# A change to a kernel

A Trainium2 kernel in raw Bass. Each change is traced through the code before it is run; then its result is given, and at the end why.

## The inputs

From the reference program:

~~~python
kernel_name = 'mk_perceiver_d1_seqx_r4_f0b60f'
~~~

The reference program's inputs, by name, type and shape:

~~~text
x: float32 [64, 32, 256]
ctx_768: float32 [64, 257, 192]
L0_xattn_Wq: float32 [256, 256]
L0_xattn_bq: float32 [256]
L0_xattn_Wk: float32 [192, 256]
L0_xattn_bk: float32 [256]
L0_xattn_Wv: float32 [192, 256]
L0_xattn_bv: float32 [256]
L0_xattn_Wo: float32 [256, 256]
L0_xattn_bo: float32 [256]
L0_attn_Wr: float32 [256, 2]
L0_attn_br: float32 [2]
L0_attn_step_bias: float32 [3]
L0_attn_ln1_g: float32 [256]
L0_attn_ln1_b: float32 [256]
L0_attn_ln2_g: float32 [256]
L0_attn_ln2_b: float32 [256]
L0_attn_ls1: float32 [256]
L0_attn_ls2: float32 [256]
L0_attn_Wqkv: float32 [256, 768]
L0_attn_Wout: float32 [256, 256]
L0_attn_Wgate: float32 [256, 256]
L0_attn_Win_ssm: float32 [256, 512]
L0_attn_conv_w: float32 [256, 1, 4]
L0_attn_conv_b: float32 [256]
L0_attn_Wout_ssm: float32 [256, 256]
L0_attn_Wg: float32 [256, 8]
L0_attn_W1: float32 [8, 256, 512]
L0_attn_W2: float32 [8, 512, 256]
L0_attn_W3: float32 [8, 256, 512]
L0_ffn_Wr: float32 [256, 8]
L0_ffn_br: float32 [8]
L0_ffn_W1: float32 [8, 256, 1024]
L0_ffn_b1: float32 [8, 1024]
L0_ffn_W2: float32 [8, 1024, 256]
L0_ffn_b2: float32 [8, 256]
~~~

## The kernel

This version passes the check below. Parts that the changes do not touch are left out, as marked.

~~~python
from contextlib import ExitStack
import numpy as np
import concourse.bass as bass
from concourse import mybir
F32 = mybir.dt.float32
I32 = mybir.dt.int32
U32 = mybir.dt.uint32
F32R = mybir.dt.float32r
ALU = mybir.AluOpType
ACT = mybir.ActivationFunctionType
AXX = mybir.AxisListType.X
P = 128
B, L, D = 64, 32, 256
S, DC = 257, 192
H, HD = 16, 16
N = B * L
T = N // P
SE = S + 1
G = 4
# ... lines 20 to 22 left out
class Mem:
    def __init__(self, nc, st, clear=False):
        self.nc, self.st, self.sems = nc, st, []
        if clear:
            st.callback(self.clear)
    def clear(self):
        self.nc.clear_and_free_semaphores(self.sems)
        self.nc.all_engine_barrier()
    def sb(self, name, shape, dt=F32):
        return self.st.enter_context(self.nc.sbuf_tensor(name, shape, dt))
    def ps(self, name, shape, dt=F32):
        return self.st.enter_context(self.nc.psum_tensor(name, shape, dt))
    def sem(self, name):
        self.sems.append(self.nc.alloc_semaphore(name))
        return self.sems[-1]
class Early:
    def __init__(self, mem, pre):
        self.mem, self.pre, self.loads, self.tensors = mem, pre, [], {}
        self.loaded = mem.sem(pre + "loaded")
# ... lines 42 to 45 left out
        self.total = 16 * len(self.loads)
    def load(self, sp):
        for dst, src in self.loads:
            sp.dma_start(dst, src).then_inc(self.loaded, 16)
# ... lines 50 to 89 left out
def query_phase(nc, io, xs, qs, finite, o, xw, csum, eps, load_early):
    with ExitStack() as st:
        p = Mem(nc, st)
        ident = p.sb("qa_ident", [P, P])
# ... lines 94 to 103 left out
        tp = p.ps("qa_tp", [P, 2, 2, 4 * P])
# ... lines 105 to 120 left out
        def _(sp):
            for c in range(4):
                sp.dma_start(xs[:, 4 * c:4 * c + 4, :],
                             io["x"].rearrange("(t p) d -> p t d", p=P)[:, 4 * c:4 * c + 4, :]).then_inc(x_loaded[c], 16)
                if c == 1:
                    sp.dma_start(ident[:], io["c_ident"]).then_inc(w_loaded, 16)
# ... lines 127 to 132 left out
        def _(pool):
# ... lines 134 to 140 left out
            pool.wait_ge(xw.loaded, xw.total)
# ... lines 142 to 154 left out
        def _(dve):
            HT = T // 2
            def measure(c):
                dve.wait_ge(x_loaded[c], 16)
                for t in range(4 * c, 4 * c + 4):
                    dve.bn_stats(stats[:, t, :], xs[:, t, :]).then_inc(stats_ready, 1)
# ... lines 161 to 185 left out
            def store_turned(c):
                if c >= 2:
                    dve.wait_ge(qp_ready, 2 * c - 2)
                for k in range(2):
                    dve.wait_ge(tp_ready, 2 * c + k + 1)
                    dve.tensor_copy(xnT[:, c % 2, k, :], tp[:, c % 2, k, :]).then_inc(xnT_ready, 1)
# ... lines 192 to 212 left out
        def _(act):
# ... lines 214 to 220 left out
            for c in range(4):
                if c == 1:
                    act.wait_ge(xw.loaded, xw.total)
# ... lines 224 to 227 left out
                if c == 2:
# ... lines 229 to 232 left out
                    for b in range(2):
                        for k in range(2):
                            act.activation(o["cs"][:, b, 0, k, 0:S], o["ctx"][:, 0, k, b, :], ACT.Copy,
                                           accum_out=csum[:, k, b:b + 1]).then_inc(o["ch_ready"], 1)
# ... lines 237 to 264 left out
        return p.sems
def cross_attention_weights(io, m):
# ... lines 267 to 270 left out
    for name, shape in (("bk", [P, 2]), ("c_ident", [P, P]), ("c_istack", [P, L]), ("c_mask4s", [P, 4]),
                        ("c_mask64", [P, 64])):
        w.add(name, shape, (whole, io[name]))
    w.add("c_maskj", [B, 4, D], (whole, io["c_maskj"]))
    w.add("bv", [P, 2], (whole, io["bv"]))
    w.add("bo", [P, D], (whole, io["bo"].partition_broadcast(P)))
# ... lines 277 to 283 stand in the diff
        wk, wv, bk, bo, cl = w["Wk"], w["Wv"], w["bk"], w["bo"], w["ctx_last"]
        ident, istack, mask64, maskj = w["c_ident"], w["c_istack"], w["c_mask64"], w["c_maskj"]
        wks, wvs, ctx, cs, v, qbd = [o[n] for n in ("wks", "wvs", "ctx", "cs", "v", "qbd")]
# ... lines 287 to 289 left out
        mx = p.sb("xa_mx", [P, 2, G])
        nm = p.sb("xa_nm", [P, 2, G])
        pr = p.sb("xa_pr", [P, 2, G, S])
        pT = p.sb("xa_pT", [P, 2, G, 2, P])
        plast = p.sb("xa_plast", [P, 2, G])
        total = p.sb("xa_total", [P, 2, G])
        rinv = p.sb("xa_rinv", [P, 2, G])
        om = p.sb("xa_om", [P, 2, D])
        tl = p.sb("xa_tl", [P, D])
# ... lines 299 to 305 stand in the diff
        xs_ready = p.sem("xa_xs_ready")
        eps_set = o["eps_set"]
# ... lines 308 to 316 left out
        kl_ready = p.sem("xa_kl_ready")
# ... lines 318 to 322 left out
        v_ready = p.sem("xa_v_ready")
        q_ready = o["q_ready"]
        s_ready = p.sem("xa_s_ready")
        clip_ready = p.sem("xa_clip_ready")
        mean_ready = p.sem("xa_mean_ready")
        mean_stored = p.sem("xa_mean_stored")
# ... lines 329 to 336 left out
        om_ready = p.sem("xa_om_ready")
        tl_ready = p.sem("xa_tl_ready")
        ol_ready = p.sem("xa_ol_ready")
# ... lines 340 to 345 stand in the diff
                step(b, b % 2, b // 2 % 2)
        def static(b):
            return isinstance(b, int)
        @block.sync
        def _(sp):
            def load_last(b, slot):
                sp.dma_start(vb[:, slot, :], vlx[bass.ds(b, 1), :, :].rearrange("b j d -> (b j) d").unsqueeze(1)
                             .to_broadcast([4, L, D])).then_inc(vb_loaded[slot], 16)
            sp.wait_ge(vl_ready, 1)
            sp.dma_start(vlx, vl[:]).then_inc(vlx_written, 16)
# ... lines 356 to 368 left out
        def _(pe):
            pe.wait_ge(w.loaded, w.total)
            def project_k(b, par, h):
                if h == 0:
                    pe.wait_ge(cr_ready, b + 1)
                    pe.wait_ge(kl_ready, b * 2)
                else:
                    pe.wait_ge(v_ready, b)
# ... lines 377 to 383 left out
            def project_v(b, par):
                pe.wait_ge(kl_ready, b * 2 + 1)
# ... lines 386 to 394 left out
            def scores(b, par):
                pe.wait_ge(q_ready, b * 2 + 2)
                for h in range(2):
                    pe.wait_ge(kl_ready, b * 2 + h + 1)
                    if not (static(b) and b == 0):
                        pe.wait_ge(clip_ready, b * 4 + (2 * h - 2))
                    for n, (a, c) in enumerate(((0, 0), (0, 1), (1, 0))):
                        for j in range(2):
                            rows = slice(64 * j, 64 * j + 64)
# ... lines 404 to 406 left out
            def turn(b, par, h):
                pe.wait_ge(exp_ready, b * 4 + (2 * h + 2))
                pe.wait_ge(pT_ready, b * 2 + h)
                for g in (2 * h, 2 * h + 1):
                    for t in range(2):
                        c = (2 * (g % 2) + t) * P
                        mm = pe.transpose(ptp[:, c:c + P], pr[:, par, g, P * t:P * t + P], ident[:])
                mm.then_inc(ptp_ready, 1)
            def values(b, par, vs, h):
                pe.wait_ge(pT_ready, b * 2 + (h + 1))
                for g in (2 * h, 2 * h + 1):
                    for t in range(2):
                        for j in range(2):
                            mm = pe.matmul(ob[64 * j:64 * j + 64, 33 * g:33 * g + 33], pT[:, par, g, t, 64 * j:64 * j + 64],
                                           v[:, vs, t, g, j, :], start=(g == 0 and t == 0),
                                           stop=(g == G - 1 and t == 1), skip_group_check=True)
                if h == 1:
                    mm.then_inc(o_ready, 1)
            def turn_output(b, par):
                pe.wait_ge(on_ready, b + 1)
                pe.wait_ge(oT_stored, b)
                for h in range(2):
                    for c in (0, 64):
# ... lines 430 to 441 stand in the diff
                    project_k(b + 2, par, 0)
                if not static(b) or b >= 1:
                    turn(b - 1, 1 - par, 1)
# ... lines 445 to 454 left out
            pe.matmul(ptp[0:B, 0:D], cl[:, 0, :], wv[:, 0, :], start=True, stop=False)
            pe.matmul(ptp[0:B, 0:D], cl[0:64, 1, :], wv[0:64, 1, :], start=False, stop=True).then_inc(vlp_ready, 1)
            project_v(0, 0)
# ... lines 458 to 473 stand in the diff
            def queries(b, par):
                if not (static(b) and b < 2):
                    pool.wait_ge(s_ready, b * 2 - 2)
                spread_queries(pool, o, w, qs, b, par)
            def groups(a):
                return a.rearrange("p (g c) -> p g c", g=G)
            def spread(a):
                return a.unsqueeze(2).to_broadcast([P, G, 64])
# ... lines 482 to 501 left out
            def step(b, par, slot):
# ... lines 503 to 513 left out
                if b < 4 or b >= B - 4:
                    c = b if b < 4 else b - B + 8
                    x = xs[:, T // 8 * c:T // 8 * c + T // 8, :]
                    pool.tensor_tensor(x, x, bo[:].unsqueeze(1).to_broadcast([P, T // 8, D]), ALU.add).then_inc(xs_ready, 1)
# ... lines 518 to 524 left out
        def _(act):
            act.wait_ge(w.loaded, w.total)
# ... lines 527 to 532 left out
            def high_context(b, par, slot):
# ... lines 534 to 539 left out
                for k in range(2):
                    act.activation(cs[:, par, 0, k, 0:S], ctx[:, slot, k, par, :], ACT.Copy,
                                   accum_out=csum[:, k, bass.ds(b, 1)]).then_inc(ch_ready, 1)
# ... lines 543 to 547 left out
            def store_v(b, par, vs):
# ... lines 549 to 551 left out
                act.activation(v[:, vs, :, :, :, 0:32].rearrange("p t g j c -> p (t g j) c"),
                               kvp[:, par, :].rearrange("p (n c) -> p n c", c=32), ACT.Copy).then_inc(v_ready, 1)
# ... lines 554 to 570 left out
        def _(dve):
            dve.wait_ge(w.loaded, w.total)
            def rest_k(b, par, h):
                dve.wait_ge(kh_ready, b * 2 + h + 1)
                dve.scalar_tensor_tensor(out=kT[:, par, 1, h, :], in0=kvp[:, (par + h) % 2, 0:SE], scalar=bk[:, h:h + 1],
                                         in1=kT[:, par, 0, h, :], op0=ALU.add, op1=ALU.subtract,
                                         accum_out=finite[:, bass.ds(b * 2 + h, 1)]).then_inc(kl_ready, 1)
            def clip(b, par, h):
# ... lines 579 to 583 left out
                for g in (2 * h, 2 * h + 1):
                    dve.tensor_scalar(pr[:, par, g, :], sc[:, g, 0:S], CLAMP, None, ALU.min, ALU.min,
                                      accum_out=mx[:, par, g:g + 1]).then_inc(clip_ready, 1)
            def bounds(b, par):
                dve.wait_ge(clip_ready, b * 4 + 4)
# ... lines 589 to 591 left out
            def store_probabilities(b, par, h):
                dve.wait_ge(ptp_ready, b * 2 + h + 1)
                dve.tensor_scalar(pT[:, par, 2 * h:2 * h + 2].rearrange("p g t c -> p (g t c)"), ptp[:], 1.0, None,
                                  ALU.min).then_inc(pT_ready, 1)
            def mask_output(b, par):
                dve.wait_ge(o_ready, b + 1)
                o = ob[:, 0:G * 33].rearrange("p (g c) -> p g c", g=G)
                dve.wait_ge(plast_ready, b + 1)
                if not (static(b) and b < 2):
                    dve.wait_ge(on_ready, b - 1)
                dve.tensor_tensor(total[:, par, :], o[:, :, 32], plast[:, par, :], ALU.add).then_inc(total_ready, 1)
                dve.tensor_tensor(om[:, par, :].rearrange("p (g j c) -> p g j c", g=G, j=2),
                                  o[:, :, 0:32].unsqueeze(2).to_broadcast([P, G, 2, 32]),
                                  mask64[:].rearrange("p (j c) -> p j c", j=2).unsqueeze(1).to_broadcast([P, G, 2, 32]),
                                  ALU.mult).then_inc(om_ready, 1)
            def invert(b, par):
                dve.wait_ge(total_ready, b + 1)
                if not (static(b) and b < 2):
                    dve.wait_ge(on_ready, b - 1)
                dve.reciprocal(rinv[:, par, :], total[:, par, :]).then_inc(rinv_ready, 1)
            def store_output(b):
                dve.wait_ge(oTp_ready, b + 1)
                if not (static(b) and b == B - 1):
                    dve.wait_ge(o_ready, b + 2)
                dve.tensor_tensor(oT[:, :, bass.ds(b * L, L)], ob[:, OT:OT + 2 * L].rearrange("p (h q) -> p h q", h=2),
                                  w["bv"][:].unsqueeze(2).to_broadcast([P, 2, L]), ALU.add).then_inc(oT_stored, 1)
            def step(b, par, slot):
# ... lines 619 to 623 left out
                if not static(b) or b >= 3:
                    store_output(b - 3)
                if not static(b) or b < B - 1:
                    rest_k(b + 1, 1 - par, 1)
                if not static(b) or b >= 1:
                    store_probabilities(b - 1, 1 - par, 0)
                bounds(b, par)
                if not static(b) or b >= 1:
                    store_probabilities(b - 1, 1 - par, 1)
# ... lines 633 to 635 left out
            rest_k(0, 0, 1)
            dve.wait_ge(vlp_ready, 1)
            dve.tensor_tensor(vl[:], ptp[0:B, 0:D].unsqueeze(1).to_broadcast([B, 4, D]), maskj[:],
# ... lines 639 to 658 stand in the diff
        "c_ident": np.eye(P, dtype=np.float32),
        "c_istack": (p[:, None] % L == np.arange(L)).astype(np.float32),
        "c_mask4s": -SCALE * (p[:, None] % 64 // HD == np.arange(4)).astype(np.float32),
        "c_mask64": (p[:, None] // L == np.arange(64) // HD).astype(np.float32),
        "c_mask4": (p[:, None] % 64 // HD == np.arange(4)).astype(np.float32),
        "c_onesr": np.ones((1, P), np.float32),
        "c_route": np.concatenate([
            (p[:, None] < p) - 1.0, np.ones((P, P)), np.tile(p % T != 0, (P, 1)), np.tile(np.arange(E), (P, 1)),
# ... lines 667 to 669 left out
        "one2": np.ones((P, 2), np.float32),
# ... lines 671 to 677 left out
class Link:
    def __init__(self, eng, sem, base=0):
        self.eng, self.sem, self.base, self.n = eng, sem, base, 0
    def __call__(self, ins):
        self.n += 1
        ins.then_inc(self.sem, 1)
        self.eng.wait_ge(self.sem, self.base + self.n)
# ... lines 685 to 687 left out
    link(dve.scalar_tensor_tensor(out=tmp, in0=tmp, scalar=-0.5, in1=ve, op0=ALU.mult, op1=ALU.mult))
    link(dve.scalar_tensor_tensor(out=rs, in0=tmp, scalar=1.5, in1=rs, op0=ALU.add, op1=ALU.mult))
def merge_weights(io, m):
    w = Early(m, "mw_")
    for name in ("g1", "b1"):
        w.add(name, [P, 2], (whole, io[name]))
# ... lines 694 to 706 stand in the diff
        ve = p.sb("mg_ve", [P, 2, T])
        rt = p.sb("mg_rt", [P, 2, T])
        rs = p.sb("mg_rs", [P, 2, T])
# ... lines 710 to 723 stand in the diff
        sqrt_ready = p.sem("mg_sqrt_ready")
        shift_ready = p.sem("mg_shift_ready")
        hd_ready = p.sem("mg_hd_ready")
        ha_ready = p.sem("mg_ha_ready")
        tp_ready = p.sem("mg_tp_ready")
        nT_stored = p.sem("mg_nT_stored")
        step = p.sem("mg_step")
# ... lines 731 to 737 stand in the diff
            return (0, 1, 2, 3) if i < 2 else (2, 3)
        def by_dve(i):
            return () if i < 2 else (0, 1)
        @block.sync
        def _(sp):
            for i in range(NG):
                sp.wait_ge(x1_ready, 2 * i + 2)
                sp.dma_start(base[:, GT * i:GT * i + GT, :], xs[:, GT * i:GT * i + GT, :]).then_inc(base_written[i], 16)
                if i == 0:
                    load_early(sp)
        @block.gpsimd
        def _(pool):
            for i in range(NG):
                pool.wait_ge(base_written[i], 16)
                if i == 0:
                    pool.wait_ge(xa_ready, XA)
                pool.wait_ge(xd_ready, GT * i + GT - XA)
                pool.dma_start(base[:, GT * i:GT * i + GT, :], xin[:, GT * i:GT * i + GT, :], accum_op=ALU.add
                               ).then_inc(base_added, 16)
        @block.tensor
        def _(pe):
# ... lines 759 to 771 stand in the diff
                pe.wait_ge(hd_ready, sum(len(by_dve(g)) for g in range(i + 1)))
                if i >= 2:
                    pe.wait_ge(nT_stored, 2 * i - 2)
                for k in range(2):
# ... lines 776 to 784 stand in the diff
        @block.vector
# ... lines 786 to 804 stand in the diff
                dve.wait_ge(x1_ready, s + 1)
                for t in (2 * s, 2 * s + 1):
                    dve.bn_stats(stats[:, t, :], xs[:, t, :]).then_inc(step, 1)
                    link.n += 1
            def scales(h):
# ... lines 810 to 818 left out
                refine(dve, link, ve[:, :, g], rt[:, :, g], rs[:, :, g], tmp[:, :, g])
                dve.scalar_tensor_tensor(out=shift[:, :, g], in0=mv[:, g, 0].unsqueeze(1).to_broadcast([P, 2, HT]), scalar=-1.0,
                                         in1=rs[:, :, g], op0=ALU.mult, op1=ALU.mult).then_inc(shift_ready, 1)
# ... lines 822 to 835 stand in the diff
                if s == 4:
                    scales(0)
            measure(NS2 - 1)
            scales(1)
            for i in (2, 3):
                for j in by_dve(i):
                    normalise(xh, 1, GT * i + j, hd_ready)
            for t in range(XA, T):
                normalise(xin, 0, t, xd_ready)
        @block.scalar
        def _(act):
# ... lines 847 to 850 left out
            def normalise(dst, a, t, ready):
                act.activation(dst[:, t, :], xs[:, t, :], ACT.Identity, bias=shift[:, a, t:t + 1],
                               scale=rs[:, a, t:t + 1]).then_inc(ready, 1)
            def store_turned(i):
                for k in range(2):
                    act.wait_ge(tp_ready, 2 * i + k + 1)
                    act.activation(nT[:, k, GT * P * i:GT * P * i + GT * P], tp[:, i % 2, k, :], ACT.Identity,
                                   bias=b1[:, k:k + 1], scale=g1[:, k:k + 1]).then_inc(nT_stored, 1)
            act.wait_ge(w.loaded, w.total)
            act.activation(first[:], g1[:, 0:1], ACT.Sqrt)
            root(0)
            act.wait_ge(shift_ready, 1)
            for i in (0, 1):
                for j in by_act(i):
                    normalise(xh, 1, GT * i + j, ha_ready)
            for t in range(XA):
                normalise(xin, 0, t, xa_ready)
# ... lines 868 to 870 left out
            for i in (2, 3):
                for j in by_act(i):
                    normalise(xh, 1, GT * i + j, ha_ready)
            for i in (1, 2, 3):
                store_turned(i)
        return p.sems
# ... lines 877 to 889 left out
def state_space_phase(nc, w, nT, xb_, sg, r_all, base_added, load_early, rc, aw, o, alpha, ws):
    with ExitStack() as st:
# ... lines 892 to 902 left out
        xb = p.ps("ss_xb", [P, 2, V2])
# ... lines 904 to 934 left out
        def _(pe):
            pe.wait_ge(w.loaded, w.total)
# ... lines 937 to 966 left out
        def _(pool):
            def step(s, par):
# ... lines 969 to 976 left out
                if s == 5:
                    pool.wait_ge(aw.loaded, aw.total)
# ... lines 979 to 981 left out
            pool.wait_ge(w.loaded, w.total)
            pool.tensor_tensor(wos[:], wos[:], ls1[:].unsqueeze(1).to_broadcast([P, 2, D]), ALU.mult).then_inc(wosl_ready, 1)
            steps(pool, step)
        @block.scalar
        def _(act):
            act.wait_ge(w.loaded, w.total)
            def step(s, par):
                act.wait_ge(x_ready, s + 1)
                act.wait_ge(conv, s * 8)
                act.activation(xp[:, :, :, 3:], xb[:].rearrange("p h (b q) -> p h b q", q=L), ACT.Copy).then_inc(x_stored, 1)
# ... lines 992 to 1003 left out
            act.wait_ge(rc.loaded, rc.total)
            for i in range(2):
                act.activation(halt[:, i, :], r_all[:, :, 1], ACT.Sigmoid,
                               bias=rc["step_bias"][:, i:i + 1]).then_inc(halt_ready, 1)
            act.activation(alpha[:], r_all[:, :, 0], ACT.Sigmoid).then_inc(alpha_ready, 1)
        @block.vector
        def _(dve):
            dve.wait_ge(w.loaded, w.total)
            dve.wait_ge(pad_ready, 1)
            def output(s, par):
                if isinstance(s, int) and s == 0:
                    dve.wait_ge(base_added, 16 * NG)
# ... lines 1016 to 1052 left out
        return p.sems
# ... lines 1054 to 1059 left out
    w.tensors.update(c_ident=rc["ident"], ls1=mw["ls1"])
# ... lines 1061 to 1063 left out
def self_attention_phase(nc, w, nT, sg, alpha, xb, stats, idle, ws, base, base_added, retired):
    with ExitStack() as st:
        p = Mem(nc, st, clear=True)
        p.sems += retired
        ident, mask4 = w["c_ident"], w["c_mask4"]
        wqk, wv, wout = w["Wqk2"], w["Wv2"], w["Wout2"]
# ... lines 1070 to 1077 left out
        oT = p.sb("sa_oT", [P, 2, P])
# ... lines 1079 to 1097 left out
        def placed(j, par):
            rows = slice(L * j, L * j + L)
# ... lines 1100 to 1102 left out
        def _(pe):
            pe.wait_ge(w.loaded, w.total)
            def step(t, par):
# ... lines 1106 to 1123 left out
                if there(t, 0):
                    for h in range(2):
                        for b in range(4):
                            for r in range(2):
                                rows = slice(64 * r, 64 * r + 64)
# ... lines 1129 to 1131 left out
                if there(t, -1):
# ... lines 1133 to 1142 left out
                    mm.then_inc(v_ready, 1)
                if there(t, 2):
                    pe.wait_ge(oT_stored, t - 1)
# ... lines 1146 to 1150 left out
                if there(t, 1):
# ... lines 1152 to 1154 left out
                    if there(t, 2):
                        pe.wait_ge(oT_stored, t - 1)
# ... lines 1157 to 1165 left out
        def _(pool):
            pool.wait_ge(w.loaded, w.total)
            for a in range(2):
                pool.memset(vbd[:, a], 0.0).then_inc(vbd_zeroed, 1)
            def step(t, par):
# ... lines 1171 to 1189 left out
                if isinstance(t, int) and t == T - 1:
                    pool.wait_ge(sg_ready, T - GT)
                    for i in range(NG - 1):
                        add_share(pool, base, sg, i).then_inc(base_added, 16)
            tiles(pool, step)
        @block.scalar
        def _(act):
# ... lines 1197 to 1206 left out
            def step(t, par):
                if there(t, 0):
                    act.wait_ge(v_ready, t + 1)
# ... lines 1210 to 1230 left out
        def _(dve):
            dve.wait_ge(w.loaded, w.total)
            def measure(c):
                dve.wait_ge(xb_ready, c + 1)
                dve.bn_stats(stats[:, bass.ds(c, 1), :].rearrange("p t c -> p (t c)"),
                             xb[:, bass.ds(c, 1), :].rearrange("p t c -> p (t c)")).then_inc(stats_ready, 1)
            dve.wait_ge(vbd_zeroed, 2)
            def step(t, par):
                if there(t, 0):
                    dve.wait_ge(s_ready, t + 1)
                    scores = sb_[:, :, 0:256].rearrange("p r (h k) -> p r h k", k=L)
                    dve.tensor_reduce(mx[:].rearrange("p (r h) -> p r h", r=2), scores, AXX, ALU.max).then_inc(mx_ready, 1)
# ... lines 1243 to 1248 left out
                if there(t, 0):
                    dve.wait_ge(exp_ready, t + 1)
                    dve.tensor_reduce(sm[:], es[:], AXX, ALU.add).then_inc(sm_ready, 1)
# ... lines 1252 to 1261 left out
                if there(t, 1):
# ... lines 1263 to 1265 left out
                    dve.tensor_copy(oT[:], otb[:, 0:2, :]).then_inc(oT_stored, 1)
                if there(t, -1):
                    dve.wait_ge(v_ready, t + 2)
# ... lines 1269 to 1274 left out
E = 8
# ... lines 1276 to 1318 left out
NG, GT = 4, T // 4
# ... lines 1320 to 1329 left out
def normalise_rows(act, xh, x, shift, rs, tiles, ready):
    for t in tiles:
        act.activation(xh[:, t, 0:D], x[:, t, :], ACT.Identity, bias=shift[:, t:t + 1], scale=rs[:, t:t + 1]).then_inc(ready, 1)
# ... lines 1333 to 1335 left out
def first_router_phase(nc, io, rc, eps, x, stats, rows, xh, lg, share, base, base_added, rs, shift, xd_ready, xa_ready, rows_written,
                       top, sel, sel_ready):
    with ExitStack() as st:
        p = Mem(nc, st)
        ident, gb, iota, ones, wg = rc["ident"], rc["gb"], rc["iota"], rc["ones"], rc["Wg"]
# ... lines 1341 to 1351 left out
        tp = p.ps("n_tp", [P, 2, 2, GT * P])
# ... lines 1353 to 1473 left out
def route_phase(nc, pre, rc, top, sel, sel_ready, weight, te, source, target, place_of, lg, capped, load, opening, early_work, scalar_work, gather,
                weight_ready=None, first=None):
    J, M2 = J2 if capped else J1, 2 * T
    with ExitStack() as st:
        p = Mem(nc, st)
        def sb(name, shape, dt=F32):
            return p.sb(pre + name, shape, dt)
        prefix, ones, reset, start, limit = [rc[n] for n in ("prefix", "ones", "reset", "first", "limit")]
# ... lines 1482 to 1493 left out
        copy_f, idle = sb("copy_f", [P, J]), sb("idle", [P, J])
# ... lines 1495 to 1639 left out
    return {"w13": w13, "w2": w2, **at, "x": m.sb("e1_x", [P, 2, D]),
            "x_loaded": [m.sem(f"e1_x_loaded{i}") for i in range(2)], "w1h_ready": m.sem("e1_w1h_ready"),
            "w3h_ready": m.sem("e1_w3h_ready"), "w3l_ready": m.sem("e1_w3l_ready")}
# ... lines 1643 to 1654 left out
def first_experts_phase(nc, rc, rows, base, shares, source, target, place_of, te, b, weight, lg, ws):
    with ExitStack() as st:
        p = Mem(nc, st)
        w13, w2, w1h, w3h, w13l = b["w13"], b["w2"], b["w1h"], b["w3h"], b["w13l"]
        x, x_loaded, w1h_ready, w3l_ready = b["x"], b["x_loaded"], b["w1h_ready"], b["w3l_ready"]
        w2s = p.sb("e1_w2s", [P, 2, 2, 4, D], F32R)
        ident, gb, ls2 = rc["ident"], rc["gb"], rc["ls2"]
# ... lines 1662 to 1879 left out
def second_router_phase(nc, io, rc, eps, base, x2, xh, xb, rs, shift, xh_ready, top, sel, sel_ready):
    with ExitStack() as st:
        p = Mem(nc, st)
        ident, iota, ones, raw, br = rc["ident"], rc["iota"], rc["ones"], rc["F_Wr"], rc["F_br"]
# ... lines 1884 to 1895 left out
        tp = p.ps("cr_tp", [P, 2, 2, GT * P])
# ... lines 1897 to 1913 left out
        def _(sp):
            for i in range(NG):
                sp.dma_start(x2[:, GT * i:GT * i + GT, :],
                             base[0:N, :].rearrange("(p t) d -> p t d", p=P)[:, GT * i:GT * i + GT, :]).then_inc(x2_loaded[i], 16)
# ... lines 1918 to 1921 left out
        def _(act):
# ... lines 1923 to 1928 left out
            def store_turned(i):
                if i >= 2:
                    act.wait_ge(lp_ready, i - 1)
                for k in range(2):
                    act.wait_ge(tp_ready, 2 * i + k + 1)
                    act.activation(xT[:, i % 2, k, :], tp[:, i % 2, k, :], ACT.Copy).then_inc(xT_ready, 1)
# ... lines 1935 to 1953 left out
        def _(pe):
# ... lines 1955 to 1971 left out
            def turn_logits(i):
                pe.wait_ge(lgT_ready, i + 1)
                pe.transpose(lq[:, i // 2, P * (i % 2):P * (i % 2) + P], lgT[:, i, :], ident[:]).then_inc(lq_ready, 1)
            pe.wait_ge(rc.loaded, rc.total)
# ... lines 1976 to 1993 left out
        def _(dve):
            link = Link(dve, step)
            dve.wait_ge(rc.loaded, rc.total)
# ... lines 1997 to 2055 left out
def second_experts_phase(nc, io, rc, rows, x2, source, target, first, b):
# ... lines 2057 to 2063 left out
    ident, b1 = rc["ident"], rc["F_b1"]
    with ExitStack() as st:
# ... lines 2066 to 2104 left out
        def _(sp):
            def load(e, par):
                sp.dma_start(b2[:, par, :], io["F_b2"][bass.ds(e, 1), :].partition_broadcast(P).rearrange("p a d -> p (a d)")).then_inc(b_loaded[par], 16)
# ... lines 2108 to 2173 left out
        def _(act):
# ... lines 2175 to 2193 left out
            def step(e, par):
                for f in range(M):
# ... lines 2196 to 2200 left out
                    act.activation(h[:, f % HB, :], hb[:, f % HB, :], ACT.Gelu,
                                   bias=b1[:, bass.ds(e, 1), f:f + 1].rearrange("p a b -> p (a b)")).then_inc(h_ready, 1)
# ... lines 2203 to 2212 left out
        def _(pool):
            def gather(e, par):
                for s in range(ST):
                    i = e * ST + s
                    gather_rows(pool, x[:, par, s, :], rows, source[:, i:i + 1]).then_inc(x_loaded[par], 16)
# ... lines 2218 to 2307 left out
def build_program(nc, io):
    with ExitStack() as st:
# ... lines 2310 to 2313 left out
        vlx = nc.dram_tensor("vlx", (B, 4, D), F32, kind="Internal").ap()
        base = nc.dram_tensor("base", (N + P, D), F32, kind="Internal").ap()
        w_loaded = m.sem("w_loaded")
        rows2_written = m.sem("rows2_written")
        base_written = [m.sem(f"base_written{i}") for i in range(NG)]
        base_added = m.sem("base_added")
# ... lines 2320 to 2331 left out
        xs = xs_oT[:, 0:T * D].rearrange("p (t d) -> p t d", d=D)
        oT = xs_oT[:, T * D:2 * T * D].rearrange("p (k n) -> p k n", k=2)
        xh2 = xs_oT[:, T * D:].rearrange("p (t d) -> p t d", d=D + 2)
        rc = routing_constants(io, m)
# ... lines 2336 to 2346 stand in the diff
                qs = m1.sb("qs", [P, 2, 2, N], F32R)
                xw = cross_attention_weights(io, m1)
# ... lines 2349 to 2355 stand in the diff
            xb = nT_xb[:, 1, :].rearrange("p (t d) -> p t d", d=D)
            at_w13 = next_place(nc)
            w13 = m0.sb("w13", [P, E * 4, F1])
            w2 = m0.sb("w2", [P, E * 4, D])
            def load_experts(sp):
                for e in range(E):
                    for c, name in enumerate(("W1", "W3")):
                        sp.dma_start(w13[:, 4 * e + 2 * c:4 * e + 2 * c + 2, :],
# ... lines 2364 to 2366 left out
            sg = oT[:].rearrange("p k (t c) -> p (k t) c", c=D)
            with ExitStack() as s2:
                m2 = Mem(nc, s2)
                aw = self_attention_weights(io, m2, rc, mw)
# ... lines 2371 to 2378 stand in the diff
            source1, target1 = m0.sb("source1", [P, J1], I32), m0.sb("target1", [P, J1], I32)
            place1 = m0.sb("place1", [P, J1], I32)
            e1 = first_experts_buffers(m0, w13, w2, (at_xs_oT, at_nT_xb, at_w13))
# ... lines 2382 to 2389 left out
            rs1, shift1 = m0.sb("rs1", [P, T]), m0.sb("shift1", [P, T])
            xd_ready, xa_ready = m0.sem("n_xd_ready"), m0.sem("n_xa_ready")
            rows1_written = [m0.sem(f"rows1_written{i}") for i in range(NG)]
            xh1 = xs
            def last_rows(act):
                normalise_rows(act, xh1, xb, shift1, rs1, range(2 * GT, T), xa_ready)
            def write_last_rows(sp):
                for i in (2, 3):
                    sp.wait_ge(xa_ready, GT * i)
# ... lines 2399 to 2413 left out
        def write_second_rows(sp):
            load_second_experts(sp, io, e2["w"], e2["w_loaded"], 0, 0)
            sp.wait_ge(weight2_ready, 1)
            for i in range(NG):
                sp.wait_ge(xh2_ready, GT * i + GT)
                sp.dma_start(rows2.rearrange("(p t) d -> p t d", p=P)[:, GT * i:GT * i + GT, :],
                             xh2[:, GT * i:GT * i + GT, :]).then_inc(rows2_written, 16)
# ... lines 2421 to 2455 left out
    io = {}
# ... lines 2457 to 2459 left out
        io[name] = nc.dram_tensor("in_" + name, v.shape, mybir.dt.from_np(v.dtype), kind="ExternalInput").ap()
# ... lines 2461 to 2464 left out
~~~

## The check

Each version is built for the chip and then run in the instruction-level simulator with its race detector on. The run must end, and the outputs must be finite and agree with the reference within bounds. A version can fail by a data race, a semaphore race, a deadlock, NaN or inf, wrong values, a read of memory that it has not written, or a refusal by the build. The simulator fills memory that was never written with NaN and refuses most reads of bytes that still belong to an earlier tile.

## Change 1, to the kernel above

~~~diff
--- before.py
+++ after.py
@@ -277,7 +277,22 @@
     w.add("ctx_last", [P, 2, B], (lambda t: t[:, 0, :], io["ctx_last"][0:P, :]),
           (lambda t: t[0:64, 1, :], io["ctx_last"][P:DC, :]))
     return w
-def cross_attention_phase(nc, io, w, xs, qs, oT, finite, csum, mean, vlx, o, load_late, retired):
+def guard_values(dve, oT, bad, mean, c, guarded):
+    n = CUT[c + 1] - CUT[c]
+    for h in range(2):
+        dve.copy_predicated(oT[:, h, P * CUT[c]:P * CUT[c + 1]].rearrange("p (b q) -> p b q", q=L),
+                            bad[:].unsqueeze(2).to_broadcast([P, 4 * n, L]),
+                            mean[:, h, 4 * CUT[c]:4 * CUT[c + 1]].unsqueeze(2).to_broadcast([P, 4 * n, L])
+                            ).then_inc(guarded, 1)
+def project_pair(pe, out, oT, wo, s):
+    for t in range(2):
+        for k in range(2):
+            mm = pe.matmul(out[:, t, :], oT[:, k, P * (2 * s + t):P * (2 * s + t) + P], wo[:, k, :],
+                           start=(k == 0), stop=(k == 1))
+    return mm
+CUT = (0, 2, 4, 8, 12, 16)
+EARLY_PAIRS = 2
+def cross_attention_phase(nc, io, w, xs, qs, oT, finite, csum, mean, vlx, o, load_late, retired, mw, rc, same, ok, bad, sc):
     with ExitStack() as st:
         p = Mem(nc, st, clear=True)
         p.sems += retired
@@ -299,7 +314,6 @@
         ol = p.sb("xa_ol", [P, D])
         on = p.sb("xa_on", [P, D])
         kvp = p.ps("xa_kvp", [P, 2, 512])
-        sc = p.ps("xa_sc", [P, G, 512])
         ptp = p.ps("xa_ptp", [P, 512])
         ob = p.ps("xa_ob", [P, 512])
         OT = 260
@@ -340,6 +354,11 @@
         on_ready = p.sem("xa_on_ready")
         oTp_ready = p.sem("xa_oTp_ready")
         oT_stored = p.sem("xa_oT_stored")
+        same_ready = p.sem("xa_same_ready")
+        ok_ready = p.sem("xa_ok_ready")
+        okb_ready = p.sem("xa_okb_ready")
+        bad_ready = p.sem("xa_bad_ready")
+        guarded = p.sem("xa_guarded")
         block = st.enter_context(nc.Block(no_gpsimd_drain=True))
         def run_steps(eng, step, first, last):
             for b in range(first, last):
@@ -430,12 +449,22 @@
                         mm = pe.matmul(ob[c:c + 64, OT + L * h:OT + L * h + L], on[:, P * h + c:P * h + c + 64], istack[:],
                                        start=True, stop=True, skip_group_check=True)
                 mm.then_inc(oTp_ready, 1)
+            def mean_values():
+                pe.wait_ge(v_ready, B)
+                pe.wait_ge(kl_ready, B * 2)
+                for h in range(2):
+                    for k, rows in ((0, P), (1, 64)):
+                        mm = pe.matmul(kvp[:, h, 0:B], wv[0:rows, k, P * h:P * h + P], csum[0:rows, k, :],
+                                       start=(k == 0), stop=(k == 1))
+                mm.then_inc(mean_ready, 1)
             def step(b, par, slot):
                 scores(b, par)
                 if not static(b) or b < B - 1:
                     project_k(b + 1, 1 - par, 1)
                 if not static(b) or b >= 1:
                     turn(b - 1, 1 - par, 0)
+                if b == B - 1:
+                    mean_values()
                 if not static(b) or b < B - 1:
                     project_v(b + 1, 1 - par)
                 if not static(b) or b < B - 2:
@@ -458,16 +487,20 @@
             project_k(1, 1, 0)
             run_steps(pe, step, 0, B)
             turn(B - 1, 1, 0)
+            pe.wait_ge(rc.loaded, rc.total)
+            pe.wait_ge(clip_ready, B * 4)
+            pe.wait_ge(ok_ready, 1)
+            pe.matmul(sc[:, 3, 0:1], rc["ones"], ok[:], start=True, stop=True).then_inc(okb_ready, 1)
             turn(B - 1, 1, 1)
             turn_output(B - 2, 0)
             values(B - 1, 1, 3, 0)
             values(B - 1, 1, 3, 1)
-            for h in range(2):
-                for k, rows in ((0, P), (1, 64)):
-                    mm = pe.matmul(kvp[:, h, 0:B], wv[0:rows, k, P * h:P * h + P], csum[0:rows, k, :],
-                                   start=(k == 0), stop=(k == 1))
-            mm.then_inc(mean_ready, 1)
+            pe.wait_ge(mw.loaded, mw.total)
+            pe.wait_ge(guarded, 2)
+            project_pair(pe, sc[:, 0, :].rearrange("p (t d) -> p t d", t=2), oT, mw["Wo"], 0)
             turn_output(B - 1, 1)
+            pe.wait_ge(guarded, 4)
+            project_pair(pe, sc[:, 1, :].rearrange("p (t d) -> p t d", t=2), oT, mw["Wo"], 1)
         @block.gpsimd
         def _(pool):
             pool.wait_ge(w.loaded, w.total)
@@ -639,20 +672,32 @@
                               ALU.mult).then_inc(vl_ready, 1)
             rest_k(1, 1, 0)
             run_steps(dve, step, 0, B)
+            dve.wait_ge(kl_ready, B * 2)
+            dve.tensor_tensor(same[:], finite[:], finite[:], ALU.is_equal).then_inc(same_ready, 1)
+            dve.wait_ge(same_ready, 1)
+            dve.tensor_reduce(ok[:], same[:], AXX, ALU.min).then_inc(ok_ready, 1)
             mask_output(B - 2, 0)
             invert(B - 2, 0)
             store_output(B - 3)
             store_probabilities(B - 1, 1, 0)
-            store_probabilities(B - 1, 1, 1)
-            mask_output(B - 1, 1)
-            invert(B - 1, 1)
-            store_output(B - 2)
+            dve.wait_ge(okb_ready, 1)
+            dve.tensor_scalar(bad[:], sc[:, 3, 0:1], float(P), None, ALU.is_lt).then_inc(bad_ready, 1)
             dve.wait_ge(mean_ready, 1)
             dve.scalar_tensor_tensor(out=mean[:], in0=kvp[:, :, 0:B], scalar=1.0 / S,
                                      in1=w["bv"][:].unsqueeze(2).to_broadcast([P, 2, B]), op0=ALU.mult, op1=ALU.add
                                      ).then_inc(mean_stored, 1)
+            store_probabilities(B - 1, 1, 1)
+            dve.wait_ge(bad_ready, 1)
+            dve.wait_ge(mean_stored, 1)
+            dve.wait_ge(oT_stored, 16)
+            guard_values(dve, oT, bad, mean, 0, guarded)
+            mask_output(B - 1, 1)
+            invert(B - 1, 1)
+            store_output(B - 2)
+            guard_values(dve, oT, bad, mean, 1, guarded)
             store_output(B - 1)
-            dve.wait_ge(mean_stored, 1)
+            dve.wait_ge(guarded, 4)
+            dve.wait_ge(oT_stored, B)
 def constants():
     p = np.arange(P)
     return {
@@ -694,13 +739,10 @@
     w.add("ls1", [P, D], (whole, io["ls1"].partition_broadcast(P)))
     w.add("Wo", [P, 2, D], (whole, by_rows(io["Wo"])))
     return w
-def merge_phase(nc, w, rc, oT, finite, mean, xs, xin, nT, idle, base, base_written, base_added, load_early):
+def merge_phase(nc, w, rc, oT, bad, mean, banks, xs, xin, nT, idle, base, base_written, base_added, load_early):
     with ExitStack() as st:
         p = Mem(nc, st)
-        wo, g1, b1, ident, ones = w["Wo"], w["g1"], w["b1"], rc["ident"], rc["ones"]
-        same = p.sb("mg_same", [P, 2 * B + 8])
-        ok = p.sb("mg_ok", [P, 1])
-        bad = p.sb("mg_bad", [P, 1], U32)
+        wo, g1, b1, ident = w["Wo"], w["g1"], w["b1"], rc["ident"]
         first = p.sb("mg_first", [P, 1])
         stats = p.sb("mg_stats", [P, T, 6])
         mv = p.sb("mg_mv", [P, T, 2])
@@ -710,14 +752,11 @@
         tmp = p.sb("mg_tmp", [P, 2, T])
         shift = p.sb("mg_shift", [P, 2, T])
         xh = idle.rearrange("p a (b d) -> p (a b) d", d=D)
-        fp = p.ps("mg_fp", [P, 512])
-        xo = p.ps("mg_xo", [P, 3, 2, D])
+        xo = banks[:].rearrange("p s (t d) -> p s t d", t=2)
         tp = p.ps("mg_tp", [P, 2, 2, GT * P])
         xd_ready = p.sem("mg_xd_ready")
         xa_ready = p.sem("mg_xa_ready")
         guarded = p.sem("mg_guarded")
-        ok_ready = p.sem("mg_ok_ready")
-        okb_ready = p.sem("mg_okb_ready")
         xo_ready = p.sem("mg_xo_ready")
         x1_ready = p.sem("mg_x1_ready")
         var_ready = p.sem("mg_var_ready")
@@ -731,7 +770,6 @@
         block = st.enter_context(nc.Block(no_gpsimd_drain=True))
         NS2 = T // 2
         XA = 3
-        CUT = (0, 2, 4, 8, 12, 16)
         def chunks_before(t):
             return sum(c <= t for c in CUT[:-1])
         def by_act(i):
@@ -759,13 +797,10 @@
             pe.wait_ge(w.loaded, w.total)
             pe.wait_ge(rc.loaded, rc.total)
             def project(s):
-                pe.wait_ge(guarded, 2 * chunks_before(2 * s + 1))
+                pe.wait_ge(guarded, 2 * (chunks_before(2 * s + 1) - EARLY_PAIRS))
                 if s >= 3:
                     pe.wait_ge(x1_ready, s - 2)
-                for t in range(2):
-                    for k in range(2):
-                        mm = pe.matmul(xo[:, s % 3, t, :], oT[:, k, P * (2 * s + t):P * (2 * s + t) + P], wo[:, k, :],
-                                       start=(k == 0), stop=(k == 1))
+                mm = project_pair(pe, xo[:, s % 3], oT, wo, s)
                 mm.then_inc(xo_ready, 1)
             def turn(i):
                 pe.wait_ge(ha_ready, sum(len(by_act(g)) for g in range(i + 1)))
@@ -776,9 +811,7 @@
                     for j in range(GT):
                         mm = pe.transpose(tp[:, i % 2, k, P * j:P * j + P], xh[:, GT * i + j, P * k:P * k + P], ident[:])
                     mm.then_inc(tp_ready, 1)
-            pe.wait_ge(ok_ready, 1)
-            pe.matmul(fp[:, 0:1], ones, ok[:], start=True, stop=True).then_inc(okb_ready, 1)
-            for s in range(NS2):
+            for s in range(EARLY_PAIRS, NS2):
                 project(s)
             for i in range(NG):
                 turn(i)
@@ -786,19 +819,9 @@
         def _(dve):
             link = Link(dve, step)
             dve.wait_ge(w.loaded, w.total)
-            link(dve.tensor_tensor(same[:], finite[:], finite[:], ALU.is_equal))
-            dve.tensor_reduce(ok[:], same[:], AXX, ALU.min).then_inc(ok_ready, 1)
-            dve.wait_ge(okb_ready, 1)
-            link(dve.tensor_scalar(bad[:], fp[:, 0:1], float(P), None, ALU.is_lt))
-            def guard(c):
-                n = CUT[c + 1] - CUT[c]
-                for h in range(2):
-                    dve.copy_predicated(oT[:, h, P * CUT[c]:P * CUT[c + 1]].rearrange("p (b q) -> p b q", q=L),
-                                        bad[:].unsqueeze(2).to_broadcast([P, 4 * n, L]),
-                                        mean[:, h, 4 * CUT[c]:4 * CUT[c + 1]].unsqueeze(2).to_broadcast([P, 4 * n, L])
-                                        ).then_inc(guarded, 1)
             def add(s):
-                dve.wait_ge(xo_ready, s + 1)
+                if s >= EARLY_PAIRS:
+                    dve.wait_ge(xo_ready, s + 1 - EARLY_PAIRS)
                 x1 = xs[:, 2 * s:2 * s + 2, :]
                 dve.tensor_tensor(x1, xo[:, s % 3], x1, ALU.add).then_inc(x1_ready, 1)
             def measure(s):
@@ -822,14 +845,12 @@
             def normalise(dst, a, t, ready):
                 dve.tensor_scalar(dst[:, t, :], xs[:, t, :], mv[:, t, 0:1], rs[:, a, t:t + 1],
                                   ALU.subtract, ALU.mult).then_inc(ready, 1)
-            guard(0)
-            guard(1)
-            guard(2)
+            guard_values(dve, oT, bad, mean, 2, guarded)
             add(0)
-            guard(3)
             add(1)
+            guard_values(dve, oT, bad, mean, 3, guarded)
             measure(0)
-            guard(4)
+            guard_values(dve, oT, bad, mean, 4, guarded)
             for s in range(2, NS2):
                 add(s)
                 measure(s - 1)
@@ -2336,11 +2357,13 @@
         top = m.sb("top", [P, T, 8])
         sel = m.sb("sel", [P, 3, T, E])
         sel_ready = [m.sem(f"sel_ready{i}") for i in range(2)]
-        with ExitStack() as s0:
+        with ExitStack() as s0, ExitStack() as shared:
             m0 = Mem(nc, s0)
             finite = m0.sb("finite", [P, 2 * B + 8])
             csum = m0.sb("csum", [P, 2, B])
             mean = m0.sb("mean", [P, 2, B])
+            same = m0.sb("same", [P, 2 * B + 8])
+            ok, bad = m0.sb("ok", [P, 1]), m0.sb("bad", [P, 1], U32)
             mw = merge_weights(io, m0)
             with ExitStack() as s1:
                 m1 = Mem(nc, s1)
@@ -2349,7 +2372,9 @@
                 mo = Mem(nc, s1)
                 opening = cross_attention_opening(mo)
                 retired = query_phase(nc, io, xs, qs, finite, opening, xw, csum, eps, xw.load)
-                cross_attention_phase(nc, io, xw, xs, qs, oT, finite, csum, mean, vlx, opening, lambda sp: (mw.load(sp), rc.load(sp)), retired + mo.sems)
+                banks = Mem(nc, shared).ps("banks", [P, G, 512])
+                cross_attention_phase(nc, io, xw, xs, qs, oT, finite, csum, mean, vlx, opening, lambda sp: (mw.load(sp), rc.load(sp)), retired + mo.sems,
+                                      mw, rc, same, ok, bad, banks)
             at_nT_xb = next_place(nc)
             nT_xb = m0.sb("nT_xb", [P, 2, T * D])
             nT = nT_xb[:, 0, :].rearrange("p (k n) -> p k n", k=2)
@@ -2371,8 +2396,9 @@
                 ao = self_attention_opening(m2)
                 with ExitStack() as s3:
                     sw = state_space_weights(io, Mem(nc, s3), mw)
-                    retired = merge_phase(nc, mw, rc, oT, finite, mean, xs, xb, nT, w13[:, 0:T // 2, :], base[0:N, :].rearrange("(p t) d -> p t d", p=P),
+                    retired = merge_phase(nc, mw, rc, oT, bad, mean, banks, xs, xb, nT, w13[:, 0:T // 2, :], base[0:N, :].rearrange("(p t) d -> p t d", p=P),
                                           base_written, base_added, sw.load)
+                    shared.close()
                     retired += state_space_phase(nc, sw, nT, xb, sg, r_all, base_added, lambda sp: (aw.load(sp), load_experts(sp)),
                                                  rc, aw, ao, alpha, ws)
                 self_attention_phase(nc, aw, nT, sg, alpha, xb, stats, xs, ws, base, base_added, retired)
~~~

### Trace

1. The hunks in order.
 - Helpers `guard_values`, `project_pair`, `CUT`, `EARLY_PAIRS = 2`; `cross_attention_phase` gains mw, rc, same, ok, bad, sc.
 - `xa_sc` goes; `sc` is now the outer `banks` [P, 4, 512]. Five semaphores are added.
 - PE: `mean_values` moves into step 63; the tail gains the ones matmul into sc bank 3 and two output projections into sc banks 0 and 1.
 - DVE tail: finite test, `bad`, mean, guards 0 and 1, final waits.
 - Merge: loses same/ok/bad/fp/xo and two semaphores; xo views `banks`; the pair loop starts at 2; guards 2 to 4 remain.
 - Builder: new stack `shared`, same/ok/bad in m0, `banks`, `shared.close()` after merge.

2. PSUM space. In attention: banks 4, kvp 2, ptp 1, ob 1, total 8. In merge: banks 4, and tp [P,2,2,512] fp32 is 4, total 8 (before: fp 1, xo 3, tp 4). `banks` is allocated after `query_phase` has left its stack. It outlives s1, whose printed direct allocations are SBUF, so PSUM release stays nested: kvp/ptp/ob leave before it, merge's tp leaves before `shared.close()`. The allocator's own rules are not printed. `state_space_phase` allocates after the close.

3. Is `b == B - 1` safe if b is a register? `run_steps` has `for b in range(first, last)`, so b is a Python int and the branch fires once, at 63.

4. `mean_values` at step 63 waits v_ready 64 and kl_ready 128. Can either hang? project_k(63,·,1), called in step 62, waits v_ready 63, so step 63 would by the same pattern wait 64; project_v(63) was issued in step 62. scores(63) has already waited kl_ready 63*2+2 = 128. turn(62, 0) is issued before, so DVE's store_probabilities(62, 0) and bounds(63) are not held by it. Overwrite of kvp: its readers are rest_k (128 done) and store_v (64 done); the K high part precedes rest_k through kh_ready. No project follows at b = 63. The last csum columns are by ACT with ch_ready; project_k(63,·,0) waited cr_ready 64. The producer that ties cr_ready to ch_ready is left out; the count fits, since K needs that context.

5. PE tail, sc bank 3. clip adds 4 per b, so `clip_ready, B * 4` = 256 means all sc reads of the last scores are complete. scores itself uses clip_ready alone to reuse sc, so clip is its reader. The ones matmul then reads `ok` after ok_ready 1. DVE computes ok directly after its steps, behind kl_ready 128 and same_ready 1, depending on no later PE work. `rc["ones"]` is guarded by rc.loaded; the load is issued by this phase's `load_late`, at a left-out line of SP. `ok` and `same` are written before their reads. finite's eight extra columns come from a phase that also receives `finite`; the writer is left out, and their values were consumed through the same test before.

6. Tail interleaving for a cycle.
 - DVE: mask(62) needs o_ready 63, issued in the PE steps; store_output(61) needs oTp_ready 62 and o_ready 63; store_probabilities(63,0) needs ptp_ready 127, which is PE's first tail item, behind pT_ready 126 from DVE step 63.
 - DVE waits okb_ready, the PE's second item, then mean_ready, from step 63.
 - PE turn(63,1) needs pT_ready 127: given before DVE's okb wait. DVE store_probabilities(63,1) then gives 128.
 - PE turn_output(62) needs on_ready 63 and oT_stored 62: mask/invert(62) and store_output(61) are earlier on DVE. values(63) needs 127 and 128, gives o_ready 64.
 - PE waits guarded 2. DVE's guard 0 follows store_probabilities(63,1) and needs nothing later from PE.
 - DVE mask(63) has o_ready 64; store_output(62) has oTp_ready 63 and o_ready 64, giving oT_stored 63. PE turn_output(63) needs that and on_ready 64.
 - Guard 1 gives guarded 4; store_output(63) gets oTp_ready 64, issued before PE's wait for 4. No cycle.

7. Data of the early pairs. Guard 0 covers columns 0 to 255, batches 0 to 7; guard 1 covers 256 to 511, batches 8 to 15. `oT_stored, 16` covers both. DVE's `bad_ready` and `mean_stored` waits close its own read-after-write on bad and mean; the Trainium skill's VectorE page says DRAIN alone would not. Pair 0 reads tiles 0 and 1, pair 1 tiles 2 and 3: matched by guarded 2 and 4. store_output(63) writes batch 63 only, apart from both.

8. Bank conflicts. While PE writes bank 0 or 1, DVE reads ob. Bank 3's only write comes before its DVE read. The PSUM page of the Trainium skill requires separation by bank and quadrant; that holds. In `project_pair` group t=0 ends before t=1 starts in the bank, so cleared bits harm no open sum.

9. The project matmuls carry no increment; does merge's add(0), which has no xo_ready wait, race? Between them lie the end of `nc.Block(no_gpsimd_drain=True)` and `clear`'s `all_engine_barrier()`. A barrier without a drain would not prove PE completion. The flag's name exempts only gpsimd from the drain. The passing merge also ends with ACT's store_turned writes to nT, with no trailing wait, and `state_space_phase`, handed that tensor, starts its own block. So block exit is relied on as completion. The block's code is not printed; this is the riskiest crossing.

10. Merge counts. s=2 (tiles 4, 5): chunks_before(5)=3, wait 2, met by guard 2. s=4: chunks_before(9)=4, wait 4, met by guard 3. s=6: 5, wait 6, guard 4. PE adds xo_ready six times; add(2) waits 1, add(7) waits 6. s=3 writes bank 0 after x1_ready 1; s=4 writes bank 1 after x1_ready 2, while guard 3 follows add(1). Guard 4 needs nothing from PE. s=2 writes bank 2, free from the start. measure's waits are unchanged. Counts close.

11. Removed waits: merge's ok_ready and okb_ready go with their matmul; bad and mean are now read across the barrier. In merge `guarded` is a fresh semaphore, so xa_guarded's 4 does not leak. Each new xa semaphore has its final value waited on before the clear: same 1, ok 1, okb 1, bad 1, guarded 4; mean_stored 1 and oT_stored 64 too.

12. Legality. copy_predicated, U32 bad, ones and F32 Wo/oT operands are the same forms as before. `xo[:, s % 3]` is [P,2,256]; the view passed in attention has the same shape. SBUF grows by about 552 bytes in phases outside merge, and semaphores by five in attention; neither total can be formed.

13. Every wait has a count that reaches it, every reused bank a guard. The riskiest new access is add(0) and add(1) reading matmuls that have no increment, closed by the block exit and `all_engine_barrier()`. The remaining doubt is that exit, the unseen `load_late` position, and space. The forecast is a pass.

Verdict before the run: it passes the check (chance of passing: 80 in 100).

### Result

The version passed the check. It also gave the right result on a Trainium2 chip.

## Why change 1 passed

A near version read memory that it had not written, or went out of bounds:

~~~text
RuntimeError: Attempt to read data for psum tensor mg_xo (id: 8) accessed memory that's potentially conflicting with
  - xa_sc (line 34, 
~~~

From that version to this one (the hunks that bear on the fault; 4 others are left out):

~~~diff
--- before.py
+++ after.py
@@ -315,5 +315,4 @@
         on = p.sb("xa_on", [P, D])
         kvp = p.ps("xa_kvp", [P, 2, 512])
-        sc = p.ps("xa_sc", [P, G, 512])
         ptp = p.ps("xa_ptp", [P, 512])
         ob = p.ps("xa_ob", [P, 512])
@@ -754,8 +753,6 @@
         shift = p.sb("mg_shift", [P, 2, T])
         xh = idle.rearrange("p a (b d) -> p (a b) d", d=D)
-        tp0 = p.ps("mg_tp0", [P, 2, GT * P])
-        xo = p.ps("mg_xo", [P, 3, 2, D])
-        tp1 = p.ps("mg_tp1", [P, 2, GT * P])
-        tp = (tp0, tp1)
+        xo = banks[:].rearrange("p s (t d) -> p s t d", t=2)
+        tp = p.ps("mg_tp", [P, 2, 2, GT * P])
         xd_ready = p.sem("mg_xd_ready")
         xa_ready = p.sem("mg_xa_ready")
@@ -2361,5 +2358,5 @@
         sel = m.sb("sel", [P, 3, T, E])
         sel_ready = [m.sem(f"sel_ready{i}") for i in range(2)]
-        with ExitStack() as s0:
+        with ExitStack() as s0, ExitStack() as shared:
             m0 = Mem(nc, s0)
             finite = m0.sb("finite", [P, 2 * B + 8])
@@ -2376,6 +2373,7 @@
                 opening = cross_attention_opening(mo)
                 retired = query_phase(nc, io, xs, qs, finite, opening, xw, csum, eps, xw.load)
+                banks = Mem(nc, shared).ps("banks", [P, G, 512])
                 cross_attention_phase(nc, io, xw, xs, qs, oT, finite, csum, mean, vlx, opening, lambda sp: (mw.load(sp), rc.load(sp)), retired + mo.sems,
-                                      mw, rc, same, ok, bad)
+                                      mw, rc, same, ok, bad, banks)
             at_nT_xb = next_place(nc)
             nT_xb = m0.sb("nT_xb", [P, 2, T * D])
@@ -2399,6 +2397,7 @@
                 with ExitStack() as s3:
                     sw = state_space_weights(io, Mem(nc, s3), mw)
-                    retired = merge_phase(nc, mw, rc, oT, bad, mean, xs, xb, nT, w13[:, 0:T // 2, :], base[0:N, :].rearrange("(p t) d -> p t d", p=P),
+                    retired = merge_phase(nc, mw, rc, oT, bad, mean, banks, xs, xb, nT, w13[:, 0:T // 2, :], base[0:N, :].rearrange("(p t) d -> p t d", p=P),
                                           base_written, base_added, sw.load)
+                    shared.close()
                     retired += state_space_phase(nc, sw, nT, xb, sg, r_all, base_added, lambda sp: (aw.load(sp), load_experts(sp)),
                                                  rc, aw, ao, alpha, ws)
~~~

The easiest place to break is the handover of two PSUM results. Attention's tail runs `project_pair` into `sc[:, 0, :]` and `sc[:, 1, :]`, and merge's `add(0)` and `add(1)` read them with no matmul of their own.

In the near version attention wrote `xa_sc` and merge read its own `mg_xo`. By declaration order both begin after two banks (`xa_kvp`, or `mg_tp0`), so `tp0` was likely placed first to make the addresses coincide. The message names a read of `mg_xo` that conflicts with `xa_sc`: the bytes still belonged to the earlier tensor. The first such read is likely `add(0)`. The deciding rule comes from the message and the check: a new tensor over old bytes does not inherit their data.

The passing version allocates `banks` once in `shared`, passes it to both phases, makes `xo` a view of it, and calls `shared.close()` only after merge. `xo[:, 0]` and `xo[:, 1]` are then banks 0 and 1 of the same tensor. Guards 0 and 1, with `guarded` 2 and 4, precede the two projections. From pair 2 on, merge's `xo_ready` waits are lowered by `EARLY_PAIRS` and its `guarded` waits by twice that; its `x1_ready` waits stay as they were. Completion across the phases rests on block exit and `all_engine_barrier()`. The block's code is not printed, but this version also gave the right result on the chip.

The trace in hindsight. The forecast was right. Steps 6, 7 and 10 carried it: the tail has no cycle, pairs 0 and 1 match `guarded` 2 and 4, and merge waits `xo_ready` 1 to 6 for six increments. Step 2 put `banks` across both phases but treated it as space only. No step said that one shared tensor is what makes the unproduced read in `add(0)` legal, which is the point the near run tests. Steps 2, 4, 5, 6, 9 and 12 leaned on unprinted code (allocator, `cr_ready` producer, `load_late` position, `values(62)`, block exit, totals). The pass settles that space sufficed, the build accepted the nesting, and block exit ordered the early matmuls in this run.

To carry over. When a change moves a producer into an earlier phase and leaves its PSUM result for a later one, check that both phases use the same tensor and that it is freed only after the last read; a matching address under a new name is refused by this simulator.
